# A change to a kernel

A Trainium2 kernel in raw Bass. Each change is traced through the code before it is run; then its result is given, and at the end why.

## The inputs

The reference program's inputs, by name, type and shape:

~~~text
L0_attn_x: float32 [4, 512, 128]
L0_attn_w_qkv: float32 [128, 384]
L0_attn_w_proj: float32 [128, 128]
L0_ffn_Wg: float32 [8, 128, 128]
L0_ffn_Wu: float32 [8, 128, 128]
L0_ffn_Wd: float32 [8, 128, 128]
L0_ffn_Wr: float32 [128, 8]
L0_ffn_temperature: float32 [1]
L1_attn_Wq: float32 [128, 128]
L1_attn_bq: float32 [128]
L1_attn_Wk: float32 [128, 128]
L1_attn_bk: float32 [128]
L1_attn_Wv: float32 [128, 128]
L1_attn_bv: float32 [128]
L1_attn_Wo: float32 [128, 128]
L1_attn_bo: float32 [128]
L1_ffn_router_w: float32 [32, 128]
L1_ffn_router_bias: float32 [32]
L1_ffn_gate_w: float32 [32, 128, 128]
L1_ffn_up_w: float32 [32, 128, 128]
L1_ffn_down_w: float32 [32, 128, 128]
L1_ffn_sgate_w: float32 [512, 128]
L1_ffn_sup_w: float32 [512, 128]
L1_ffn_sdown_w: float32 [128, 512]
~~~

## The kernel

This version passes the check below. Parts that the changes do not touch are left out, as marked.

~~~python
import math
from contextlib import ExitStack
import numpy as np
import concourse.bass as bass
from concourse import mybir
F32 = mybir.dt.float32
F32R = mybir.dt.float32r
U32 = mybir.dt.uint32
I32 = mybir.dt.int32
ALU = mybir.AluOpType
ACT = mybir.ActivationFunctionType
AX = mybir.AxisListType.X
P = 128
class Signal:
    def __init__(self, sem, step=1):
        self.sem, self.step, self.base = sem, step, 0
        self.inc = sem, step
    def __call__(self, n):
        return self.sem, self.base + n * self.step
    def ends(self, n):
        self.base += n * self.step
def build(nc, a, out):
    B, S, D = a["x"].shape
    T = B * S
    NT = T // P
    TB = S // P
    GW = 4 * P
    NG = T // GW
    PE, DVE, SCL, POOL, SP = nc.tensor, nc.vector, nc.scalar, nc.gpsimd, nc.sync
    with ExitStack() as ctx:
        def sb(name, shape, dt=F32, scope=ctx):
            return scope.enter_context(nc.sbuf_tensor(name, shape, dt))
        def signal(name, step=1):
            return Signal(ctx.enter_context(nc.semaphore(name)), step)
        banks = ctx.enter_context(nc.psum_tensor("banks", [P, 8, 512], F32))
        bank = [banks[:, n, :] for n in range(8)]
# ... lines 37 to 47 left out
        ones, before = sb("ones", [P, P]), sb("before", [P, P])
# ... lines 49 to 133 left out
        dve_chain, pool_chain = signal("dve_chain"), signal("pool_chain")
        links = {"dve": 0, "pool": 0}
        def DV(instruction):
            instruction.then_inc(*dve_chain.inc)
            links["dve"] += 1
            DVE.wait_ge(*dve_chain(links["dve"]))
# ... lines 140 to 143 left out
        def keep_busy(n, b):
            for _ in range(n):
                PE.matmul(b[:, 0:3 * D], ident[:, :], wqkv[:, :], start=True, stop=True)
        def keep_warm(n, b):
            for _ in range(n):
# ... lines 149 to 151 left out
        class Norm:
            def __init__(self, first, turn=None, order=None):
                self.first, self.turn, self.order = first, turn or range(first, first + NG), order or range(first, first + NG)
# ... lines 155 to 168 left out
            def normalise(self, g):
                DVE.wait_ge(*rstd_ready(self.order[g] + 1))
                if self.first:
                    DVE.wait_ge(*norms[self.first // NG - 1].transposed(g))
# ... lines 173 to 190 left out
        norms = [Norm(NG * n) for n in range(4)] + [Norm(16, (16, 17, 19, 21), (16, 17, 19, 20)), Norm(20, (18, 20, 22, 23), (18, 21, 22, 23))]
        x_high, x_low = sb("x_high", [P, T], F32R), sb("x_low", [P, T], F32R)
        class Expert:
            def __init__(self, name, scope=ctx):
                self.w = sb(f"w{name}", [P, 3, P], F32, scope)
                self.high, self.low = (sb(f"w_{n}{name}", [P, 2, P], F32R, scope) for n in ("high", "low"))
# ... lines 197 to 210 left out
        top = sb("top", [P, NT, 8])
# ... lines 212 to 214 left out
        class FFN0:
            E = 8
# ... lines 217 to 236 left out
            def route(n):
                lo, hi = FFN0.PARTS[n]
                ids, N = slice(4 * lo, 4 * hi), 4 * (hi - lo)
# ... lines 240 to 246 left out
                yield "read"
# ... lines 248 to 252 left out
                yield "powers"
# ... lines 254 to 257 left out
                yield "cubes"
                DV(DVE.tensor_reduce(out=total, in_=w, axis=AX, op=ALU.add))
                DVE.tensor_scalar(none, total, 1e-8, None, ALU.is_lt)
                for t in range(4 * lo, 4 * hi):
                    last = DVE.max(out=top[:, t, :], in_=r["d"][:, t, 0:8])
                DV(last)
                yield "zone"
                for t in range(4 * lo, 4 * hi):
                    last = DVE.max_index(out=topi[:, t, :], in_max=top[:, t, :], in_values=r["d"][:, t, 0:8])
                DV(last)
                DV(DVE.tensor_copy(topf[:, ids, 0:2], topi[:, ids, 0:2]))
                yield "best"
# ... lines 270 to 275 left out
                yield "two"
# ... lines 277 to 281 left out
                yield "weights"
        NE, TOPK, SHARED = 32, 4, 4
        ROWS = P // 2
        PAIRS_OF_TILES = (T * TOPK // ROWS + NE) // 2
        QUADS = PAIRS_OF_TILES // 4
        FIRST_TILES = (T * TOPK * (NG - 1) // NG - NE * (ROWS - 1)) // (8 * ROWS) * 8
        FIRST_PAIRS, FIRST_QUADS = FIRST_TILES // 2, FIRST_TILES // 8
        BACK_QUADS = (T * TOPK * (NG - 2) // NG + NE * (ROWS - 1) + 8 * ROWS - 1) // (8 * ROWS)
        HALF_QUADS = (T * TOPK * (NG - 2) // NG - NE * (ROWS - 1)) // (8 * ROWS)
        SLOT, GOAL_WEIGHT, WEIGHT = slice(D, D + TOPK), slice(D + TOPK, ROW), slice(D + 2 * TOPK, ROW)
# ... lines 292 to 303 left out
        def parts_of(flat):
            taken = [0]
            def part(*shape):
                start = taken[0]
                taken[0] += math.prod(shape)
                piece = flat[:, start:taken[0]]
# ... lines 310 to 315 stand in the diff
        tT_mm, t_ready, goal_ready, odd_ready = (signal(n) for n in ("tT_mm", "t_ready", "goal_ready", "odd_ready"))
        pair_mm, silu_ready, hr_ready, hrT_mm, hrT_ready = (signal(n) for n in ("pair_mm", "silu_ready", "hr_ready", "hrT_mm", "hrT_ready"))
        rows_mm, rows_out_ready = signal("rows_mm"), signal("rows_out_ready")
        back_loaded = [signal(f"back_loaded{g}", 16) for g in range(NG)]
# ... lines 320 to 326 left out
        sp_register = [SP.alloc_register(f"sp_row{n}") for n in range(16)]
        hot, product, mask = (r[n] for n in "bcd")
        def product3(ps, expert, n, cols):
            PE.matmul(ps, expert.high[:, n, :], x_high[:, cols], start=True, stop=False)
# ... lines 331 to 340 stand in the diff
                self.place, self.row_of = own_sb("place", [P, 4 * TOPK]), own_sb("row_of", [P, NG, 4 * TOPK], U32)
                self.taken, self.sums, self.start = own_sb("taken", [P, 2 * NE]), own_sb("sums", [P, 2, 2 * NE]), own_sb("start", [P, 2, NE])
                self.column, self.tiles_of, self.taken_row = own_sb("column", [32, 8]), own_sb("tiles_of", [32, 2, 32]), own_sb("taken_row", [P, NE])
                self.spread32 = product[0:32, :, :].rearrange("p t e -> p (t e)")[:, 0:3 * P].rearrange("p (c j) -> p c j", j=P)
                self.chosen = own_sb("chosen", [P, NE])
                self.within, self.opened = own_sb("within", [P, 2, 2, NE]), own_sb("opened", [P, 2, 2, NE])
                self.found, self.facts = own_sb("found", [P, 2, 3, 2, NE]), own_sb("facts", [P, 2, 4])
                self.power, self.whole = own_sb("power", [P, 4, TOPK]), own_sb("whole", [P, 4, TOPK])
                self.table = own_sb("table", [1, 2, 2, PAIRS_OF_TILES], I32)
                self.expert_at, self.spare_at, self.valid = (own_sb(n, [P, PAIRS_OF_TILES]) for n in ("expert_at", "spare_at", "valid"))
# ... lines 351 to 358 stand in the diff
                SCL.wait_ge(*self.norm.ready(g))
                SCL.copy(x_high[:, cols], xnT[:, cols]).then_inc(*x_high_ready.inc)
            def scalar_exp(self, g):
                SCL.wait_ge(*route_exp_in(self.ins + g + 1))
                SCL.activation(self.power[:, :, :], self.power[:, :, :], ACT.Tanh, scale=0.5).then_inc(*route_exp_done.inc)
            def pool_dispatch(self, g, power_after, other_after=None, other_norm=None):
                POOL.wait_ge(*rows_ready(g + 1))
# ... lines 366 to 372 left out
            def vector_group(self, g, updated):
                ts, ids = range(4 * g, 4 * g + 4), slice(4 * g, 4 * g + 4)
                self.norm.statistics(g, updated[g])
                yield "variance"
                self.norm.normalise(g)
                yield "normalised"
                power, whole = self.power[:, :, :], self.whole[:, :, :]
                logits = bank[7][:, 0:P].rearrange("p (t e) -> p t e", e=NE)
                DVE.wait_ge(*logits_done(self.splits + g + 1))
                for t in ts:
                    last = DVE.max(out=top[:, t, :], in_=logits[:, t - 4 * g, :])
                DV(last)
                DVE.tensor_tensor(power, top[:, ids, 0:TOPK], top[:, ids, 0:1].broadcast_to([P, 4, TOPK]), ALU.subtract).then_inc(*route_exp_in.inc)
                yield "scores"
                for t in ts:
                    last = DVE.max_index(out=topi[:, t, :], in_max=top[:, t, :], in_values=logits[:, t - 4 * g, :])
# ... lines 389 to 391 left out
                yield "top"
                hot4, product4 = (h[:, :, :].rearrange("p (t n) e -> p t n e", n=TOPK) for h in (hot, product))
                DV(DVE.tensor_tensor(hot4, iota_e[:, :].unsqueeze(1).unsqueeze(1).broadcast_to([P, 4, TOPK, NE]),
                                     experts.unsqueeze(3).broadcast_to([P, 4, TOPK, NE]), ALU.is_equal))
                yield "hot"
# ... lines 397 to 405 left out
                yield "counted"
                total = red["a"][:, ids]
                DVE.wait_ge(*route_exp_done(self.outs + g + 1))
# ... lines 409 to 415 left out
                yield "weights"
                DVE.wait_ge(*rank_mm(g + 1))
                rank = bank[7][:, P:2 * P].rearrange("p (t e) -> p t e", e=NE)
                DV(DVE.tensor_tensor(product4, hot4, rank.unsqueeze(2).broadcast_to([P, 4, TOPK, NE]), ALU.mult))
                DV(DVE.tensor_reduce(out=self.place[:, :], in_=product[:, :, :], axis=AX, op=ALU.add))
                DVE.scalar_tensor_tensor(out=self.row_of[:, g, :].rearrange("p (t n) -> p t n", n=TOPK), in0=experts, scalar=float(T),
                                         in1=self.place[:, :].rearrange("p (t n) -> p t n", n=TOPK),
                                         op0=ALU.mult, op1=ALU.add).then_inc(*rows_ready.inc)
                yield "rows"
            def vector_low(self, g):
                cols = slice(g * GW, (g + 1) * GW)
                DVE.wait_ge(*x_high_ready(self.splits + g + 1))
                DVE.tensor_tensor(x_low[:, cols], xnT[:, cols], x_high[:, cols], ALU.subtract).then_inc(*sorted_low_ready.inc)
            def tensor_logits(self, g):
                if g:
                    PE.wait_ge(*rows_ready(g))
# ... lines 432 to 434 left out
                for t in range(4):
                    cols = slice((4 * g + t) * P, (4 * g + t + 1) * P)
# ... lines 437 to 439 left out
            def tensor_rank(self, g):
                PE.wait_ge(*mask_ready(g + 1))
                rank = bank[7][:, P:2 * P]
                m = mask[:, 4 * g:4 * g + 4, :].rearrange("p t e -> p (t e)")
                PE.matmul(rank, before[:, :], m, start=True, stop=False, skip_group_check=True)
                if g:
                    PE.wait_ge(*rows_ready(g))
                    PE.matmul(rank, ones[:, :], self.so_far[:, g, :].unsqueeze(1).broadcast_to([P, 4, NE]),
                              start=False, stop=False, skip_group_check=True)
                for t in range(3):
                    last = PE.matmul(rank[:, (t + 1) * NE:P], ones[:, :], mask[:, 4 * g + t, :].unsqueeze(1).broadcast_to([P, 3 - t, NE]),
                                     start=False, stop=t == 2, skip_group_check=True)
                last.then_inc(*rank_mm.inc)
            def diagonal(self, pairs):
                return hot[:, :, :].rearrange("p t e -> p (t e)")[:, 0:6 * pairs].rearrange("p (h c j) -> p h c j", h=2, c=3)
            def vector_first_table(self):
                column, tiles_of, spread32 = self.column, self.tiles_of, self.spread32
                taken, sums, start = self.taken, self.sums, self.start
                ps = bank[5]
                DVE.wait_ge(*count_mm(1))
                DV(DVE.tensor_copy(column[:, 0:2], ps[0:32, 0:2]))
# ... lines 461 to 463 left out
                DV(DVE.tensor_reduce(out=column[:, 2:4], in_=tiles_of[:, :, :], axis=AX, op=ALU.add))
                DV(DVE.tensor_tensor(column[:, 3:4], column[:, 3:4], column[:, 2:3], ALU.subtract))
                DVE.tensor_tensor(spread32[:, 1:3, :], ones[0:32, :].unsqueeze(1).broadcast_to([32, 2, P]),
# ... lines 467 to 473 stand in the diff
                DV(DVE.tensor_scalar(taken[:, :], sums[:, 1, :], float(FIRST_TILES), None, ALU.min))
                DV(DVE.scalar_tensor_tensor(out=taken[:, :], in0=taken[:, :], scalar=sums[:, 1, NE:NE + 1], in1=sums[:, 0, :],
# ... lines 476 to 482 stand in the diff
                ps, pairs = bank[7], PAIRS_OF_TILES - FIRST_PAIRS
                DVE.wait_ge(*count_mm(2))
                DV(DVE.tensor_copy(column[:, 1:5:3], ps[0:32, 0:2]))
# ... lines 486 to 492 left out
                yield
                DVE.wait_ge(*upto_mm(2))
                DV(DVE.tensor_copy(sums[:, :, :], ps[:, 0:4 * NE].rearrange("p (v c) -> p v c", v=2)))
                DV(DVE.tensor_tensor(start[:, 0, :], sums[:, 0, NE:2 * NE], self.taken_row[:, :], ALU.subtract))
                self.vector_facts(ps, 3)
                self.vector_diagonal(pairs)
                yield
                self.vector_table_out(ps, 2, slice(FIRST_PAIRS, PAIRS_OF_TILES))
                yield
            def vector_facts(self, ps, facts_of_tile):
                within, opened, found, facts, sums, start = self.within, self.opened, self.found, self.facts, self.sums, self.start
                def all2(ap):
                    return ap.unsqueeze(1).broadcast_to([P, 2, 2, NE])
                DV(DVE.tensor_tensor(start[:, 1, :], start[:, 0, :], sums[:, 0, 0:NE], ALU.subtract))
                DVE.tensor_tensor(start[:, 1, :], start[:, 1, :], sums[:, 1, NE:2 * NE], ALU.add)
                own = own2[:, :].unsqueeze(2).unsqueeze(3).broadcast_to([P, 2, 2, NE])
                DVE.tensor_tensor(within[:, :, :, :], all2(sums[:, :, 0:NE]), own, ALU.is_le)
                DV(DVE.tensor_tensor(opened[:, :, :, :], all2(sums[:, :, NE:2 * NE]), own, ALU.is_le))
                DV(DVE.tensor_tensor(within[:, :, :, :], opened[:, :, :, :], within[:, :, :, :], ALU.subtract))
                DVE.tensor_tensor(found[:, :, 0, :, :], all2(iota_e[:, :].unsqueeze(1).broadcast_to([P, 2, NE])), within[:, :, :, :], ALU.mult)
                if facts_of_tile == 3:
                    DVE.tensor_tensor(found[:, :, 2, :, :], all2(ps[:, 4 * NE:5 * NE].unsqueeze(1).broadcast_to([P, 2, NE])), within[:, :, :, :], ALU.mult)
# ... lines 515 to 525 left out
            def vector_table_out(self, ps, nth, js):
                valid = self.valid[:, js]
                DVE.wait_ge(*spread_mm(nth))
                spread = ps[:, 0:6 * (js.stop - js.start)].rearrange("p (h c j) -> p h c j", h=2, c=3)
                DVE.tensor_copy(self.table[0:1, :, :, js], spread[0:1, :, 0:2, :].rearrange("o h c j -> o c h j"))
                DV(DVE.tensor_scalar(valid, spread[:, 0, 2, :], row64[:, 0:1], None, ALU.is_gt))
                DVE.scalar_tensor_tensor(out=self.expert_at[:, js], in0=spread[:, 0, 0, :], scalar=1.0, in1=valid, op0=ALU.add, op1=ALU.mult)
                DVE.scalar_tensor_tensor(out=self.spare_at[:, js], in0=spread[:, 0, 2, :], scalar=row64[:, 0:1], in1=spare[:, js],
                                         op0=ALU.is_le, op1=ALU.mult).then_inc(*table_ready.inc)
            def tensor_spread(self, ps, nth, pairs):
                PE.wait_ge(*spread_ready(nth))
                of_tile = self.diagonal(pairs).rearrange("p h c j -> p h (c j)")
                PE.matmul(ps[0:64, 0:6 * pairs], ones[:, 0:64], of_tile[:, :, :].rearrange("p h c -> p (h c)"), start=True, stop=True)
                PE.matmul(ps[64:P, 0:3 * pairs], ones[:, 0:64], of_tile[:, 1, :], start=True, stop=True).then_inc(*spread_mm.inc)
            def tensor_sums(self, ps):
# ... lines 541 to 547 stand in the diff
                PE.matmul(ps[0:32, 1:2], self.so_far[:, NG - 1, :], ones[:, 0:1], start=True, stop=True).then_inc(*count_mm.inc)
                yield
# ... lines 550 to 560 stand in the diff
                PE.wait_ge(*tiles_ready(2))
                self.tensor_sums(ps)
                PE.matmul(ps[:, P:P + NE], self.spread32[:, 0, :], ident[0:32, 0:32], start=True, stop=True).then_inc(*upto_mm.inc)
                yield
                self.tensor_spread(ps, 2, PAIRS_OF_TILES - FIRST_PAIRS)
                yield
# ... lines 567 to 582 left out
            def tensor_gate_up(self, s, experts, fresh=None):
                g, e = divmod(s - self.first, SHARED)
                q, cols = s % 2, slice(g * GW, (g + 1) * GW)
                if s > 1:
                    PE.wait_ge(*silu_done(s - 1))
                if fresh is not None:
# ... lines 589 to 595 left out
            def tensor_down(self, s, experts):
                g, e = divmod(s - self.first, SHARED)
                PE.wait_ge(*hidden_done(s + 1))
                if e == 0 and g > 1:
                    PE.wait_ge(*shared_added(g - 1))
# ... lines 601 to 607 stand in the diff
                last.then_inc(*down_done.inc)
            def tiles(self, room):
                own_sb, table = self.own_sb, self.table
# ... lines 611 to 621 left out
                late = range(self.now, self.steps)
# ... lines 623 to 635 left out
                def sync_engine():
# ... lines 637 to 643 left out
                    SP.wait_ge(*table_ready(1))
# ... lines 645 to 647 left out
                    for q in range(QUADS):
                        if q == HALF_QUADS:
                            SP.wait_ge(*third_dispatched(4 * TOPK))
                        if q == FIRST_QUADS:
                            SP.wait_ge(*table_ready(2))
# ... lines 653 to 663 left out
                        if q == 3 and self.following:
# ... lines 665 to 669 left out
                    if self.output is not None:
# ... lines 671 to 677 left out
                def pool_engine():
                    for q in range(QUADS):
                        if self.following and q in NORM_AT:
                            self.following.power(NORM_AT.index(q))
# ... lines 682 to 686 left out
                def scalar_engine():
                    expert = {}
                    def experts_of(q):
                        if q == FIRST_QUADS:
                            SCL.wait_ge(*table_ready(2))
# ... lines 692 to 702 left out
                    def silu(q):
                        SCL.wait_ge(*quad(pair_mm, q))
                        if q == 0:
                            SCL.wait_ge(*hidden_done(self.now))
# ... lines 707 to 709 left out
                    def evict_hT(q):
                        SCL.wait_ge(*quad(hrT_mm, q))
                        if q == 0:
                            SCL.wait_ge(*down_done(self.now))
# ... lines 714 to 717 left out
                    def load_last_rows(q):
                        if q == HALF_QUADS:
                            SCL.wait_ge(*third_dispatched(4 * TOPK))
                        if q == FIRST_QUADS:
                            SCL.wait_ge(*table_ready(2))
# ... lines 723 to 734 left out
                    SCL.wait_ge(*table_ready(1))
                    SCL.wait_ge(*routed.loaded(8))
                    odd_weights(0)
                    for n in range(QUADS):
# ... lines 739 to 744 left out
                        if self.following and SPLIT_AT <= n < SPLIT_AT + SHARED:
# ... lines 746 to 748 left out
                    for s in late:
                        self.scalar_shared(s)
                        if self.following and s - self.now in TURN_AT:
                            self.following.copy(TURN_AT.index(s - self.now))
                def vector_engine():
# ... lines 754 to 758 left out
                    def goals(q):
                        rows, js = tile[q % 3], slice(4 * q, 4 * q + 4)
                        DVE.wait_ge(*loaded(q))
                        DV(DVE.tensor_tensor(match[:, :, :], rows[:, :, SLOT], self.expert_at[:, js].unsqueeze(2).broadcast_to([P, 4, TOPK]), ALU.is_equal))
                        DV(DVE.tensor_tensor(both[:, :, :, :], rows[:, :, GOAL_WEIGHT].rearrange("p i (c n) -> p i c n", n=TOPK),
# ... lines 764 to 783 left out
                    next(self.rest_of_vector)
                    for n in range(QUADS):
                        hidden(n)
                        if n == 0:
                            next(self.rest_of_vector)
# ... lines 789 to 794 left out
                        if self.following and SPLIT_AT < n <= SPLIT_AT + SHARED:
# ... lines 796 to 798 left out
                    if self.following:
                        self.following.statistics(0, self.combined[0])
                    for s in late:
                        self.vector_shared(s)
                        g, e = divmod(s - self.first, SHARED)
                        if s == self.now:
                            self.vector_sum(1)
                        if self.following and s == self.now + 1:
                            self.following.statistics(1, self.combined[1])
                        if self.following and s == self.now + 3:
                            self.following.normalise(0)
                        if self.following and s == self.now + 5:
                            self.following.normalise(1)
# ... lines 812 to 814 left out
                def tensor_engine():
                    PE.wait_ge(*table_ready(1))
# ... lines 817 to 823 left out
                    def experts_of(q):
                        if q == FIRST_QUADS:
                            PE.wait_ge(*table_ready(2))
# ... lines 827 to 829 left out
                    def weights(q, i, h, cols):
# ... lines 831 to 833 left out
                    def gate_up_rows(q):
                        PE.wait_ge(*odd_ready(q + 1))
                        for i in range(4):
                            for h in range(2):
                                rows = slice(i * P + ROWS * h, i * P + ROWS * h + ROWS)
                                last = PE.matmul(pairs(q)[ROWS * h:ROWS * h + ROWS, i, :], t[q % 2][:, rows], weights(q, i, h, slice(0, 2 * P)),
# ... lines 840 to 846 left out
                    def down_rows(q):
                        PE.wait_ge(*quad(hrT_ready, q))
                        for i in range(4):
                            for h in range(2):
                                rows = slice(i * P + ROWS * h, i * P + ROWS * h + ROWS)
                                last = PE.matmul(bank[7][ROWS * h:ROWS * h + ROWS, i * P:(i + 1) * P], hT[q % 2][:, rows],
                                                 weights(q, i, h, slice(2 * P, 3 * P)), start=True, stop=True)
                        last.then_inc(*rows_mm.inc)
                    transposes(0)
                    next(self.rest_of_tensor)
                    experts_of(0)
                    for n in range(QUADS):
# ... lines 859 to 866 left out
                        if n == 0:
                            next(self.rest_of_tensor)
                        if n == 1:
                            PE.wait_ge(*table_ready(2))
# ... lines 871 to 879 left out
                    self.tensor_gate_up(late[0], kept, 8 if self.following else None)
                    for s in late:
                        if s + 1 in late:
                            self.tensor_gate_up(s + 1, kept, 8 if self.following and s + 1 < self.now + SHARED else None)
                        if self.following and s - self.now in TURN_AT:
                            self.following.transposes(TURN_AT.index(s - self.now))
# ... lines 886 to 890 left out
                tensor_engine()
                for s in (mask_ready, rank_mm, rows_ready, shared_added, combined, sorted_low_ready):
                    s.ends(NG)
# ... lines 894 to 899 stand in the diff
                for s in (goal_ready, odd_ready):
                    s.ends(QUADS)
                for s in (tT_mm, t_ready, pair_mm, silu_ready, hr_ready, hrT_mm, hrT_ready, rows_mm, rows_out_ready):
                    s.ends(QUADS)
                for p in range(3):
                    tile_loaded[p].ends(8 * len(range(p, QUADS, 3)))
                for p in range(6):
                    returned[p].ends(4 * len(range(p, QUADS, 6)))
                for s in back_loaded:
                    s.ends(1)
            def store(self, g):
                SP.wait_ge(*self.combined[g])
                SP.dma_start(self.output[:, 4 * g:4 * g + 4, :], x[:, 4 * g:4 * g + 4, :]).then_inc(*stored.inc)
# ... lines 913 to 931 left out
        def stage_ends(splits, steps, loaded, ins, outs):
            for s in (x_high_ready, logits_done):
                s.ends(splits)
            for s in (gate_done, up_done, down_done, silu_done, hidden_done):
                s.ends(steps)
            for s in (w_high_ready, w_low_ready):
                s.ends(sum(loaded))
            for n in range(2):
                expert_loaded[n].ends(loaded[n])
            route_exp_in.ends(ins)
            route_exp_done.ends(outs)
# ... lines 943 to 948 left out
        def low_part(expert, i, engine=POOL):
            engine.wait_ge(*w_high_ready(i + 1))
            engine.tensor_tensor(expert.low[:, :, :], expert.w[:, 0:2, :], expert.high[:, :, :], ALU.subtract).then_inc(*w_low_ready.inc)
        def ffn0(updated, outer, norm, srt=None, following=None):
# ... lines 953 to 955 left out
            experts = kept + [Expert(f"{n}_{name}", inner) for n in range(4, 12 if srt else 8)]
            ys = [sb(f"ys{p}_{name}", [P, GW], F32, inner) for p in range(2)]
            fresh = experts[0:8] if first else experts[4:12]
            known = 0 if first else 4
            rows, STEPS = FFN0.E, NG * FFN0.E
            steps = STEPS + (4 * SHARED if srt else 0)
            now = srt.now if srt else STEPS
            summed = [added(rows * (g + 1)) for g in range(NG)]
# ... lines 964 to 969 left out
            split_at = {3: 1, 9: 2, 11: 3} if first else {1: 1, 5: 2, 6: 3}
            low_at = {4: 1, 9: 2, 11: 3} if first else {2: 1, 5: 2, 6: 3}
            logits_at = {1: 1, 9: 2, 11: 3} if first else {1: 1, 5: 2, 6: 3}
# ... lines 973 to 979 stand in the diff
            def add(engine, s):
                g = s // rows
                xg = x[:, 4 * g:4 * g + 4, :]
                engine.wait_ge(*scaled_done(s + 1))
                if s % rows:
# ... lines 985 to 998 left out
            def pool_engine():
                def low(g):
                    cols = slice(g * GW, (g + 1) * GW)
# ... lines 1002 to 1005 left out
                low(0)
# ... lines 1007 to 1014 left out
                for s in range(POOL_ADDS):
                    for i in weights_at.get(s, ()):
# ... lines 1017 to 1020 left out
                    if s in low_at:
                        low(low_at[s])
                    if srt and s == rows - 1:
                        srt.norm.power(0)
                    for g in range(NG - 1):
                        if following and s == rows * (g + 1) + 1:
                            following.power(g)
# ... lines 1028 to 1031 left out
            def scalar_engine():
# ... lines 1033 to 1045 left out
                def scale(s):
                    g, e = divmod(s, rows)
                    if s in (0, rows, 2 * rows):
# ... lines 1049 to 1056 left out
                for s in range(now):
# ... lines 1058 to 1064 left out
                    for i in weights_at.get(s, ()):
# ... lines 1066 to 1068 left out
                    for g in following_at(s, "copy"):
                        following.copy(g)
# ... lines 1071 to 1082 left out
            def vector_engine():
                def split(g):
                    cols = slice(g * GW, (g + 1) * GW)
# ... lines 1086 to 1101 left out
                assert next(routes[0]) == "read"
                if not first:
                    norm.statistics(2, updated[2])
                for piece in ("powers", "cubes"):
                    assert next(routes[0]) == piece
                routed_at = {0: ((0, "zone"), (0, "best"), (0, "two")), 1: ((0, "weights"),), 3: ((1, "read"),),
                             5: ((1, "powers"), (1, "cubes")), 6: ((1, "zone"),), 7: ((1, "best"), (1, "two")), 8: ((1, "weights"),),
                             11: ((2, "read"),), 12: ((2, "powers"), (2, "cubes")), 13: ((2, "zone"),), 14: ((2, "best"), (2, "two")),
                             15: ((2, "weights"),)}
                if not first:
                    routed_at = {0: ((0, "zone"), (0, "best"), (0, "two")), 1: ((0, "weights"),), 2: ((1, "read"),), 3: ((1, "powers"),),
                                 4: ((1, "cubes"), (1, "zone")), 5: ((1, "best"),), 6: ((1, "two"),), 7: ((1, "weights"), (2, "read")),
                                 8: ((2, "powers"), (2, "cubes")), 9: ((2, "zone"),), 10: ((2, "best"), (2, "two")), 11: ((2, "weights"),)}
                pieces = [srt.vector_group(g, summed) for g in range(NG)] if srt else []
                tables = srt.vector_first_table() if srt else None
                if srt:
                    srt.rest_of_vector = srt.vector_rest_table()
                for s in range(now):
# ... lines 1120 to 1126 left out
                    for n, piece in routed_at.get(s, ()):
                        assert next(routes[n]) == piece
# ... lines 1129 to 1134 left out
                    for piece in Sorted.VECTOR[1:]:
                        for g in groups_at(s, piece):
                            assert next(pieces[g]) == piece
                    for g in groups_at(s, "low"):
# ... lines 1139 to 1146 stand in the diff
                        assert next(pieces[g]) == "variance"
                    for g in following_at(s, "statistics"):
                        following.statistics(g, summed[g])
                    for g in following_at(s, "normalised"):
# ... lines 1151 to 1156 stand in the diff
                def gate_up(s):
                    if s >= STEPS:
                        return srt.tensor_gate_up(s, experts[8:12], 4 if s < STEPS + SHARED else None)
                    g, e = divmod(s, rows)
                    q, cols = s % 2, slice(g * GW, (g + 1) * GW)
# ... lines 1162 to 1171 left out
                def down(s):
# ... lines 1173 to 1176 left out
                    keep_warm({9: 18}.get(s, 0) if srt else {6: 12}.get(s, 0), bank[4 + s % 2])
                    PE.wait_ge(*hidden_done(s + 1))
                    for j in range(4):
                        last = PE.matmul(bank[4 + s % 2][:, j * P:(j + 1) * P], hT[s % 2][:, j * P:(j + 1) * P], experts[s % rows].w[:, 2, :],
# ... lines 1181 to 1187 left out
                keep_warm(2, bank[5])
                if first:
                    PE.wait_ge(*route_loaded(2))
# ... lines 1191 to 1197 stand in the diff
                for s in range(now):
                    if s + 1 < now:
                        gate_up(s + 1)
# ... lines 1201 to 1204 left out
                    for g in following_at(s, "transposes"):
                        following.transposes(g)
# ... lines 1207 to 1210 left out
                    for g in groups_at(s, "rank"):
                        srt.tensor_rank(g)
                    if s == STEPS + Sorted.FIRST_TABLE[0]:
# ... lines 1214 to 1222 stand in the diff
            vector_engine()
            tensor_engine()
            inner.close()
            if srt:
                srt.tiles(down_done(STEPS))
            stage_ends(2 * NG if srt else NG, steps, (8, 4) if srt else (4, 4), 3 + (NG if srt else 0), 9 + (NG if srt else 0))
            x_low_ready.ends(NG)
            wtab_ready.ends(3)
            scaled_done.ends(STEPS)
            added.ends(STEPS)
# ... lines 1233 to 1236 left out
        HALF = [slice(0, 64), slice(64, P)]
# ... lines 1238 to 1240 left out
        def attn0(updated, scope, norm):
            def own(name, shape):
                return sb(name, shape, F32, scope)
# ... lines 1244 to 1250 left out
            NG4, MAXROWS = P // GH, slice(STACK, STACK + H)
            qS = sb("qS", [STACK + H, NG4, T], F32R, scope)
# ... lines 1253 to 1331 left out
            def item(i):
                k = PAIRS[i % NK]
                return i // NK, k, slice(32 * (k // 2), 32 * (k // 2) + 32)
# ... lines 1335 to 1342 left out
            def pool_engine():
                norm.power(NG - 1)
                attn0_constants()
                for b in range(B):
                    cols = slice(b * S, (b + 1) * S)
# ... lines 1348 to 1385 left out
            def scalar_engine():
                SCL.wait_ge(*smalls)
                for b in range(B):
                    if b == 2:
                        norm.copy(NG - 1)
                    cols = slice(b * S, (b + 1) * S)
# ... lines 1392 to 1395 left out
                def exp3(i):
                    b, k, _ = item(i)
# ... lines 1398 to 1440 left out
                def rows_of_maxima(b, half):
                    SCL.wait_ge(*mT_mm(2 * b + half + 1))
                    cols = slice(half * 2 * P, (half + 1) * 2 * P)
# ... lines 1444 to 1469 left out
            def vector_engine():
# ... lines 1471 to 1475 left out
                def sums(b, src, lm, ready):
# ... lines 1477 to 1479 left out
                def q_landmarks(b):
                    sums(b, qT, qlm, q_ready)
                def k_landmarks(b):
                    sums(b, kT, klm, k_ready).then_inc(*lm_sum.inc)
# ... lines 1484 to 1509 left out
                def max3(i):
                    b, k, _ = item(i)
# ... lines 1512 to 1620 left out
                for b in range(B + 1):
                    for piece, halves in enumerate(AHEAD[b]):
                        for i in halves:
                            maxima(i)
                        if b and piece == 0:
                            reciprocals(b - 1)
                        if b and piece == 1:
                            divide1(b - 1)
                        if b and piece == 3:
                            residual(b - 1)
            def tensor_engine():
                PE.wait_ge(*smalls)
                for b in range(B):
                    cols = slice(b * S, (b + 1) * S)
# ... lines 1635 to 1655 left out
                def scores3(i):
                    b, k, rows = item(i)
# ... lines 1658 to 1661 left out
                    PE.matmul(bank[i % 4][:, :], Qp(b, k)[rows], kT[rows, b * S:(b + 1) * S], start=True, stop=True).then_inc(*s3_mm.inc)
# ... lines 1663 to 1696 left out
                def values3(q):
                    PE.wait_ge(*e3t_ready(4 * q + 2))
                    PE.wait_ge(*e3t_ready(4 * q + 3))
                    for j in range(TB):
                        for i in range(4 * q, 4 * q + 4):
                            b, k, rows = item(i)
                            last = PE.matmul(bank[4 + q % 2][rows, 0:P], v_sb[:, b * TB + j, rows], E3T[i % 8][:, j * P:(j + 1) * P],
# ... lines 1704 to 1731 left out
                def scores1(i):
# ... lines 1733 to 1741 left out
                    rows = slice(b * S + t * P, b * S + (t + 1) * P)
                    for g in (2 * h, 2 * h + 1):
                        last = PE.matmul(bank[i % 2][:, (g % 2) * 4 * M:(g % 2 + 1) * 4 * M], qS[0:STACK, g, rows],
                                         KS[b][0:STACK, 4 * M * g:4 * M * (g + 1)], start=True, stop=True)
                    last.then_inc(*s1_mm.inc)
                for n in range(6):
                    for b in range(B):
# ... lines 1749 to 1752 left out
                        times(b, A[b], slice(0, TC), AA_mm)
                    for b in range(B):
# ... lines 1755 to 1757 left out
                        times(b, Q[b], slice(0, TC), QQ_mm)
# ... lines 1759 to 1804 left out
                def output(b):
# ... lines 1806 to 1818 left out
                for b in range(B + 1):
                    def ahead(piece):
                        for i in AHEAD[b][piece]:
# ... lines 1822 to 1848 left out
                    if b:
                        output(b - 1)
# ... lines 1851 to 1866 left out
            for signal_of_b in (q_mm, k_mm, v_mm, q_ready, k_ready, v_ready):
                signal_of_b.ends(B)
            res_done.ends(B)
            return done
        def attn1(earlier, outer, norm, srt):
# ... lines 1872 to 1886 left out
            sc_mm, mw_ready, ew_ready, ew_scaled = (signal(n) for n in ("sc_mm", "mw_ready", "ew_ready", "ew_scaled"))
            ewT_mm, ewT_ready, ov_mm, oT_ready, po_mm = (signal(n) for n in ("ewT_mm", "ewT_ready", "ov_mm", "oT_ready", "po_mm"))
            done = [res_done(b + 1) for b in range(B)]
# ... lines 1890 to 1896 stand in the diff
                earlier.pool_pair(2)
                srt.norm.power(0)
                norm.power(2)
# ... lines 1900 to 1904 left out
            def scalar_engine():
# ... lines 1906 to 1965 left out
                for s in range(now):
# ... lines 1967 to 1973 left out
            def vector_engine():
# ... lines 1975 to 1993 left out
                tables, srt.rest_of_vector = srt.vector_first_table(), srt.vector_rest_table()
                def routed_piece(b, piece):
                    assert next(pieces[b]) == piece
# ... lines 1997 to 2000 left out
                for b in range(B):
                    if b:
                        maximum(b, 0)
                        maximum(b, 1)
                        for piece in ("scores", "top"):
                            routed_piece(b - 1, piece)
# ... lines 2007 to 2009 left out
                        for piece in ("hot", "counted", "weights", "rows"):
                            routed_piece(b - 1, piece)
# ... lines 2012 to 2029 left out
                for s in range(now):
# ... lines 2031 to 2033 left out
                        srt.vector_shared_add(g - 1)
                    for piece in Sorted.VECTOR[1:]:
                        if s == LATE[piece]:
# ... lines 2037 to 2043 stand in the diff
                srt.vector_shared_add(1)
            def tensor_engine():
                PE.wait_ge(*smalls)
# ... lines 2047 to 2067 left out
                def scores(b, h):
                    PE.wait_ge(*q_ready(b + 1))
                    PE.wait_ge(*k_ready(b + 1))
                    for k, w in enumerate(HALVES[h]):
                        win = slice(w * 64, w * 64 + P)
# ... lines 2073 to 2089 left out
                def output(b):
# ... lines 2091 to 2100 left out
                tables, srt.rest_of_tensor = srt.tensor_first_table(), srt.tensor_rest_table()
# ... lines 2102 to 2104 left out
                for b in range(B):
# ... lines 2106 to 2126 left out
                    output(b)
# ... lines 2128 to 2133 left out
                for s in range(now):
                    if s < now - 1:
                        srt.tensor_gate_up(s + 1, kept)
                    if s == LATE["transposes"]:
                        srt.norm.transposes(LAST, 3)
                    if s == LATE["logits"]:
# ... lines 2140 to 2146 stand in the diff
                    srt.tensor_down(s, kept)
            pool_engine()
            scalar_engine()
            vector_engine()
# ... lines 2151 to 2154 left out
            stage_ends(NG, steps, (0, 0), NG, NG)
            for signal_of_b in (q_mm, k_mm, q_ready, k_ready, res_done):
                signal_of_b.ends(B)
            for signal_of_half in (v_mm, v_ready):
                signal_of_half.ends(2 * B)
        constants()
        with ExitStack() as scope:
            updated = ffn0([s(1) for s in x_loaded], scope, norms[0], following=norms[1])
        clear_sorted_rows(range(EARLY))
# ... lines 2164 to 2173 stand in the diff
            two.store(g)
        SP.wait_ge(*stored(NG))
_X = "x wqkv wproj Wr temp WrT rbias Wq Wk Wv Wo bq bk bv bo ffn0_w ffn1_w".split()
def kernel(**inputs):
# ... lines 2178 to 2183 left out
    rows = lambda w: w.reshape(4, P, w.shape[1])
    g0, u0, d0 = (i[f"L0_ffn_{n}"] for n in ("Wg", "Wu", "Wd"))
    g1 = _np.concatenate([t(rows(i["L1_ffn_sgate_w"])), t(i["L1_ffn_gate_w"])])
    u1 = _np.concatenate([t(rows(i["L1_ffn_sup_w"])), t(i["L1_ffn_up_w"])])
# ... lines 2188 to 2206 left out
~~~

## The check

Each version is built for the chip and then run in the instruction-level simulator with its race detector on. The run must end, and the outputs must be finite and agree with the reference within bounds. A version can fail by a data race, a semaphore race, a deadlock, NaN or inf, wrong values, a read of memory that it has not written, or a refusal by the build. The simulator fills memory that was never written with NaN and refuses most reads of bytes that still belong to an earlier tile.

## Change 1, to the kernel above

~~~diff
--- before.py
+++ after.py
@@ -310,6 +310,7 @@
                 return piece if len(shape) == 1 else piece.rearrange("p (a b) -> p a b", b=shape[1])
             return part
         mask_ready, rank_mm, rows_ready, dispatched = signal("mask_ready"), signal("rank_mm"), signal("rows_ready"), signal("dispatched", 16)
+        sums_read = signal("sums_read")
         count_mm, tiles_ready, upto_mm, spread_ready, spread_mm, table_ready = (
             signal(n) for n in ("count_mm", "tiles_ready", "upto_mm", "spread_ready", "spread_mm", "table_ready"))
         tile_loaded, returned = ([signal(f"{n}{p}", 16) for p in range(m)] for n, m in (("tile_loaded", 3), ("returned", 6)))
@@ -331,10 +332,11 @@
             PE.matmul(ps, expert.high[:, n, :], x_low[:, cols], start=False, stop=False)
             return PE.matmul(ps, expert.low[:, n, :], x_high[:, cols], start=False, stop=True)
         class Sorted:
-            def __init__(self, name, scope, norm, splits, steps, ins, outs, following, output=None):
+            def __init__(self, name, scope, norm, splits, steps, ins, outs, spread_home, following, output=None):
                 def own_sb(n, shape, dt=F32):
                     return sb(f"{n}_{name}", shape, dt, scope)
                 self.own_sb, self.scope, self.norm, self.following, self.output = own_sb, scope, norm, following, output
+                self.spread_home = spread_home
                 self.splits, self.first, self.steps, self.ins, self.outs = splits, steps, steps + 4 * SHARED, ins, outs
                 self.now = steps + 2 * SHARED
                 self.so_far = own_sb("so_far", [P, NG + 1, NE])
@@ -351,8 +353,7 @@
             VECTOR = ("variance", "normalised", "scores", "top", "hot", "counted", "weights", "rows")
             SOON = dict(variance=0, normalised=1, transposes=2, copy=3, logits=3, split=4, scores=4, top=4, hot=5, counted=5,
                         exp=5, rank=5, weights=6, rows=6, low=7)
-            FIRST_TABLE = (1, 2, 3)
-            SPREAD = dict(SOON, top=5, hot=6, counted=6, rank=6, weights=7, rows=7, low=9)
+            FIRST_TABLE = (1, 2, 6, 7)
             def scalar_split(self, g):
                 cols = slice(g * GW, (g + 1) * GW)
                 SCL.wait_ge(*up_done(self.first // NG * (g + 1)))
@@ -467,7 +468,9 @@
                                   column[:, 2:4].unsqueeze(2).broadcast_to([32, 2, P]), ALU.mult).then_inc(*tiles_ready.inc)
                 yield
                 DVE.wait_ge(*upto_mm(1))
-                DV(DVE.tensor_copy(sums[:, :, :], ps[:, 0:4 * NE].rearrange("p (v c) -> p v c", v=2)))
+                DVE.tensor_copy(sums[:, :, :], ps[:, 0:4 * NE].rearrange("p (v c) -> p v c", v=2)).then_inc(*sums_read.inc)
+                yield
+                DVE.wait_ge(*sums_read(1))
                 DV(DVE.tensor_copy(start[:, 0, :], sums[:, 0, NE:2 * NE]))
                 self.vector_facts(ps, 2)
                 self.vector_diagonal(FIRST_PAIRS)
@@ -476,7 +479,7 @@
                                             op0=ALU.subtract, op1=ALU.add))
                 DV(DVE.tensor_tensor(self.taken_row[:, :], taken[:, 0:NE], taken[:, NE:2 * NE], ALU.subtract))
                 yield
-                self.vector_table_out(ps, 1, slice(0, FIRST_PAIRS))
+                self.vector_table_out(self.spread_home, 1, slice(0, FIRST_PAIRS))
                 yield
             def vector_rest_table(self):
                 column, tiles_of, spread32, sums, start = self.column, self.tiles_of, self.spread32, self.sums, self.start
@@ -541,7 +544,7 @@
                 PE.matmul(ps[:, 0:64], self.spread32[:, 1, :], upto[:, :], start=True, stop=True)
                 PE.matmul(ps[:, 64:P], self.spread32[:, 2, :], upto[:, :], start=True, stop=False, skip_group_check=True)
                 return PE.matmul(ps[:, 64:P], self.spread32[:, 1, :], ones[0:32, 0:64], start=False, stop=True, skip_group_check=True)
-            def tensor_first_table(self):
+            def tensor_first_table(self, last_rows=None):
                 ps = bank[5]
                 PE.wait_ge(*rows_ready(NG - 1))
                 PE.matmul(ps[0:32, 0:1], self.so_far[:, NG - 2, :], ones[:, 0:1], start=True, stop=True)
@@ -550,11 +553,15 @@
                 PE.wait_ge(*tiles_ready(1))
                 self.tensor_sums(ps).then_inc(*upto_mm.inc)
                 yield
-                self.tensor_spread(ps, 1, FIRST_PAIRS)
+                yield
+                if last_rows is not None:
+                    PE.wait_ge(*last_rows)
+                self.tensor_spread(self.spread_home, 1, FIRST_PAIRS)
                 yield
             def tensor_rest_table(self):
                 ps = bank[7]
                 PE.wait_ge(*rows_ready(NG))
+                PE.wait_ge(*table_ready(1))
                 PE.matmul(ps[0:32, 0:1], self.so_far[:, NG, :], ones[:, 0:1], start=True, stop=True)
                 PE.matmul(ps[0:32, 1:2], self.taken_row[0:1, :], ones[0:1, 0:1], start=True, stop=True).then_inc(*count_mm.inc)
                 yield
@@ -601,7 +608,7 @@
                 elif e == 0 and self.first:
                     PE.wait_ge(*scaled_done(self.first - 1 + g))
                 if e == 0 and g == 1:
-                    PE.wait_ge(*table_ready(1))
+                    PE.wait_ge(*(sums_read(1) if self.first else table_ready(1)))
                 for j in range(4):
                     last = PE.matmul(bank[4 + g % 2][:, j * P:(j + 1) * P], hT[s % 2][:, j * P:(j + 1) * P], experts[e].w[:, 2, :],
                                      start=e == j == 0, stop=e == j == SHARED - 1, skip_group_check=True)
@@ -894,6 +901,7 @@
                 pair_added.ends(2)
                 for s in (count_mm, tiles_ready, upto_mm, spread_ready, spread_mm, table_ready):
                     s.ends(2)
+                sums_read.ends(1)
                 dispatched.ends(4 * TOPK * (NG - 2))
                 third_dispatched.ends(4 * TOPK)
                 last_dispatched.ends(4 * TOPK)
@@ -973,7 +981,7 @@
             scalar_route_at = {3: 1, 11: 2} if first else {2: 1, 7: 2}
             weights_at = {1: (4, 5), 2: (6, 7)} if first else {0: (0, 1), 1: (2, 3), 6: (4, 5), 7: (6, 7)}
             def groups_at(s, piece):
-                return [g for g in range(NG) if srt and s == rows * (g + 1) + (srt.SPREAD if g in (1, 2) else srt.SOON)[piece]]
+                return [g for g in range(NG) if srt and s == rows * (g + 1) + srt.SOON[piece]]
             FOLLOWING = [dict(statistics=1, normalised=6, transposes=8, copy=9)] + [dict(statistics=1, normalised=4, transposes=5, copy=6)] * 2
             def following_at(s, piece):
                 return [g for g in range(NG - 1) if following and s == rows * (g + 1) + FOLLOWING[g][piece]]
@@ -1139,8 +1147,6 @@
                         srt.vector_low(g)
                     if s - STEPS in Sorted.FIRST_TABLE:
                         next(tables)
-                    if srt and s == now - 1:
-                        next(srt.rest_of_vector)
                     if POOL_ADDS < s <= STEPS:
                         add(DVE, s - 1)
                     for g in groups_at(s, "variance"):
@@ -1151,6 +1157,7 @@
                         following.normalise(g)
                 if srt:
                     srt.vector_shared_add(1)
+                    next(srt.rest_of_vector)
                 else:
                     add(DVE, STEPS - 1)
             def tensor_engine():
@@ -1191,7 +1198,7 @@
                 FFN0.logits(0, norm)
                 norm.transposes(1)
                 keep_warm(3, bank[5])
-                tables = srt.tensor_first_table() if srt else None
+                tables = srt.tensor_first_table(rows_ready(NG)) if srt else None
                 if srt:
                     srt.rest_of_tensor = srt.tensor_rest_table()
                 gate_up(0)
@@ -1214,9 +1221,9 @@
                         PE.wait_ge(*scaled_done(STEPS))
                     if s - STEPS in Sorted.FIRST_TABLE:
                         next(tables)
-                    if srt and s == now - 1:
-                        next(srt.rest_of_tensor)
                     down(s)
+                if srt:
+                    next(srt.rest_of_tensor)
             sync_engine()
             pool_engine()
             scalar_engine()
@@ -1890,7 +1897,7 @@
             steps = 4 * SHARED
             LATE = dict(normalised=1, transposes=2, copy=2, logits=3, split=3, scores=3, top=4, hot=4, counted=4, exp=4, rank=5,
                         weights=5, rows=5, low=6)
-            FIRST_TABLE = (0, 1, 2)
+            FIRST_TABLE = {0: 1, 1: 2, 2: 1}
             now = srt.now
             LAST = B - 1
             def pool_engine():
@@ -2037,7 +2044,7 @@
                             routed_piece(LAST, piece)
                     if s == LATE["low"]:
                         srt.vector_low(LAST)
-                    if s in FIRST_TABLE:
+                    for _ in range(FIRST_TABLE.get(s, 0)):
                         next(tables)
                     if s == now - 1:
                         next(srt.rest_of_vector)
@@ -2140,7 +2147,7 @@
                         srt.tensor_logits(LAST)
                     if s == LATE["rank"]:
                         srt.tensor_rank(LAST)
-                    if s in FIRST_TABLE:
+                    for _ in range(FIRST_TABLE.get(s, 0)):
                         next(tables)
                     if s == now - 1:
                         next(srt.rest_of_tensor)
@@ -2164,10 +2171,10 @@
         with ExitStack() as scope:
             updated = attn0(updated, scope, norms[1])
         with ExitStack() as scope:
-            one = Sorted("0", scope, norms[3], NG, 32, 3, 9, norms[4])
+            one = Sorted("0", scope, norms[3], NG, 32, 3, 9, bank[7][:, 2 * P:4 * P], norms[4])
             ffn0(updated, scope, norms[2], srt=one)
         with ExitStack() as scope:
-            two = Sorted("1", scope, norms[5], 0, 0, 0, 0, None, out.rearrange("b (t p) d -> p (b t) d", p=P))
+            two = Sorted("1", scope, norms[5], 0, 0, 0, 0, bank[5], None, out.rearrange("b (t p) d -> p (b t) d", p=P))
             attn1(one, scope, norms[4], two)
         for g in (2, 3):
             two.vector_sum(g)
~~~

### Trace

1. Diff in order.
- New semaphore `sums_read`, step 1.
- `Sorted` gets `spread_home`.
- `FIRST_TABLE` (1,2,3) becomes (1,2,6,7), and `SPREAD` goes.
- `vector_first_table`: the `sums` copy increments `sums_read`, a yield is added, and table-out reads `spread_home`.
- `tensor_first_table`: bare yield, optional wait `last_rows`, spread into `spread_home`.
- `tensor_rest_table`: added wait `table_ready(1)`.
- `tensor_down`: at g==1 it waits `sums_read(1)` or `table_ready(1)`.
- `sums_read.ends(1)` in the tile stage.
- `groups_at` uses `SOON` for all groups.
- ffn0: the first step of both rest tables moves behind the loop.
- attn1: `FIRST_TABLE = {0: 1, 1: 2, 2: 1}` on both engines.
- Homes: `bank[7][:, 2 * P:4 * P]` for `one`, `bank[5]` for `two`.

2. Sizes. The printed code implies NG = 4 and T = 2048. FIRST_TILES = (6144 - 2016)//512*8 = 64, so FIRST_PAIRS = 32 and a spread is 6*32 = 192 columns. The home of `one` is 256 columns, 256 to 447 used. Logits hold 0 to 127 of bank 7 and rank 128 to 255. The output stays inside one 2 KiB bank. Partitions 64 to 127 are written for only 96 columns, which is h = 0. The all-partition reads use `spread[:, 0, ...]`, and h = 1 is read only on partition 0. No unwritten read arises.

3. Generator trips in ffn0 with STEPS = 32 and now = 40. `s - STEPS in Sorted.FIRST_TABLE` fires at s = 33, 34, 38, 39. DVE: 33 column, 34 `sums` copy, 38 facts, diagonal and taken, 39 table-out. PE: 33 counts, 34 sums, 38 bare yield, 39 spread. Four yields on each side meet four `next` calls. attn1: 1+2+1 = 4 on each side, at s = 0, 1, 2. No StopIteration. `FIRST_TABLE[0]` in the `scaled_done(STEPS)` line still reads the class tuple, giving s = 33.

4. Does the diagonal in `hot`, now at s = 38, clobber group 3's routing? `SOON` gives hot and counted at 37, weights and rows at 38. On DVE the pieces of `Sorted.VECTOR[1:]` come before `next(tables)` in the same trip, so `hot4` has been used. In the other direction, `spread32` lives in `product`, written at 33 and read by PE at 34. DVE waits `upto_mm(1)` at 34, before `product` is rewritten at 37 or later. Closed both ways. Whether a left-out Pool line reads `hot` is not printed.

5. Bank 5 in `one`. The sums sit there after 34, and `tensor_down(36)` (g = 1, e = 0) writes bank 4+1. It now waits `sums_read(1)`, incremented by the copy of `ps[:, 0:4 * NE]`. Does `vector_facts(ps, 2)` at 38 read bank 5 afterwards? Its printed PSUM read is under `if facts_of_tile == 3`. Lines 515 to 525 are left out. The printed part closes it, since the spread no longer goes to bank 5.

6. Bank 7 in `one` at s = 39. The spread's `start=True` clears written bits for the whole bank in its quadrants (the Trainium skill, PSUM page), and a bank shared by PE and DVE at one time would collide. `PE.wait_ge(*last_rows)` is `rows_ready(4)`. It is incremented by the DVE op that follows the rank reads, each of which went through `DV`, and the logits reads of "top" are earlier. No logits or rank accumulation is open: the last rank matmul was at 37. `rows_ready(NG)` is evaluated while base is 0, because `ends` runs only in `tiles`. Value 4 is right.

7. Next writer of bank 7: the rest table's count at column 0. PE waits `table_ready(1)`, incremented by the last DVE read of the spread. Does that increment cover the earlier `tensor_copy` and `expert_at` reads? The PSUM page states VectorE's queue is strict FIFO, and the VectorE page says the next op starts only once the pipe has emptied. The increment sits on the last of them, so these reads precede it.

8. `taken_row` is written at DVE 38 after `rows_ready(4)`, so the old `rows_ready(NG)` wait alone would not order PE's read of it. `table_ready(1)` comes from DVE 39, after the `DV` on `taken_row`. The read is covered. In `two`, `taken_row` is written at s = 1 and `table_ready(1)` comes at 2, while the rest step is at 7.

9. Deadlock question at the end of ffn0. PE 38: gate_up(39), bare yield, down(38). DVE 38: rows and diagonal, needing `rank_mm(4)` from PE 37 and the exp. PE 39: waits rows(4) and `spread_ready(1)`, both DVE 38; spread; then down(39), which needs hidden 39. DVE 39 does its hidden work from gate_up(39), already issued, then waits `spread_mm(1)`. After the loop DVE runs `vector_shared_add(1)`, needing downs already issued by PE, then waits `count_mm(2)`. PE after down(39) waits `table_ready(1)`, which DVE 39 gives without anything further from PE. There is no cycle. PE 36 waits `sums_read(1)`, given at DVE 34 after `upto_mm(1)` of PE 34.

10. attn1. `self.first` is 0, so down(4) waits `table_ready(1)`, given at DVE s = 2. The spread into `bank[5]` waits `spread_ready(1)`, which follows the DVE read of the sums. Downs 0 to 3 use bank 4. At s = 7 PE's new wait is already met. `last_rows` is None, and the home is not shared with rank.

11. `sums_read` counts: 1 in `one`, `ends(1)`, then target 2 in `two`. Only DVE increments it, and DVE itself waits for it, with the other wait on PE at 36 far ahead of the second increment through later handshakes such as `count_mm` and `table_ready`. No other increment can meet either wait.

12. Dropping `SPREAD` for groups 1 and 2. Example g = 1: scores and top at 20, hot and counted at 21 with PE rank at 21, weights and rows at 22, low at 23. Rank waits `mask_ready(2)`, and `weights` waits the exp at 21. FFN0's own routes, sharing `r["d"]`, end at s = 11. `vector_low(1)` waits `x_high_ready`, whose copy waits `up_done(16)`, so group 1's FFN0 products have finished with `x_low`. g = 2: rows at 30, before PE needs `rows_ready(3)` at 33. Ordered.

13. Moved rest step. DVE's `count_mm(2)` read and the `spread32` rewrite come after `spread_mm(1)`. The `hot` diagonal read by PE also ended before that. In `tiles` the remaining `next` calls keep their number and order. `spread_home` slices are ordinary PSUM operands of PE and DVE, legal for both, with one PSUM input per DVE op.

14. Weighing. No printed line opens a fault. The riskiest new access is the spread in bank 7 beside logits and rank. It is closed ahead by `PE.wait_ge(*last_rows)` and behind by `PE.wait_ge(*table_ready(1))`. What remains is another user of bank 7 or `hot` in left-out lines. The forecast is that the version passes.

Verdict before the run: it passes the check (chance of passing: 86 in 100).

### Result

The version passed the check. It also gave the right result on a Trainium2 chip.

## Why change 1 passed

A near version failed with a data race:

~~~text
RaceCondition: Single-core race (core 0)
WRITE(taken_row_0) without proper synchronization with prior op READ(taken_row_0) which is PE instruction #2552, but this WRITE is only synchronized with PE instructions through #2534.
Prior Instruction I-6866 :  PE Matmult out=[dt.float32@banks_set+3585:[[4096, 32], [1, 1]]] in=[dt.float32@ones_set:[[128, 1], [1, 1]], dt.float32@taken_row_0_set:[[32, 1], [1, 32]]] start_tensor_calc=True stop_tensor_calc=True tile_size=(32, 32) tile_position=(0, 0)  update:S[count_mm]++1
[cut]
~~~

From that version to this one:

~~~diff
--- before.py
+++ after.py
@@ -562,4 +562,5 @@
                 ps = bank[7]
                 PE.wait_ge(*rows_ready(NG))
+                PE.wait_ge(*table_ready(1))
                 PE.matmul(ps[0:32, 0:1], self.so_far[:, NG, :], ones[:, 0:1], start=True, stop=True)
                 PE.matmul(ps[0:32, 1:2], self.taken_row[0:1, :], ones[0:1, 0:1], start=True, stop=True).then_inc(*count_mm.inc)
@@ -1147,6 +1148,4 @@
                     if s - STEPS in Sorted.FIRST_TABLE:
                         next(tables)
-                    if srt and s == now - 1:
-                        next(srt.rest_of_vector)
                     if POOL_ADDS < s <= STEPS:
                         add(DVE, s - 1)
@@ -1159,4 +1158,5 @@
                 if srt:
                     srt.vector_shared_add(1)
+                    next(srt.rest_of_vector)
                 else:
                     add(DVE, STEPS - 1)
@@ -1222,7 +1222,7 @@
                     if s - STEPS in Sorted.FIRST_TABLE:
                         next(tables)
-                    if srt and s == now - 1:
-                        next(srt.rest_of_tensor)
                     down(s)
+                if srt:
+                    next(srt.rest_of_tensor)
             sync_engine()
             pool_engine()
~~~

The easiest break is PE's read of `taken_row` in `tensor_rest_table`. In `one`, DVE now runs the `next(tables)` step that writes it at s = 38. Group 3's `rows` piece, which raises `rows_ready` to 4, precedes it in the same trip. So `PE.wait_ge(*rows_ready(NG))` no longer covers the write. In the original kernel `FIRST_TABLE = (1, 2, 3)` put the write at s = 34, before `rows` at 38, and that wait sufficed.

The near version lacked `PE.wait_ge(*table_ready(1))`. Its message names the pair: the write of `taken_row_0` against PE's matmul read, with `update:S[count_mm]++1` and output at banks offset 3585 = 7*512 + 1, which is `ps[0:32, 1:2]` in bank 7. PE could read before DVE wrote. The spread's `spread_ready` wait evidently did not cover it, likely because its increment precedes the `taken` lines; that increment is not printed.

`table_ready` is incremented at the end of `vector_table_out`, after the `DV` on `taken_row`, so the added wait orders the read. The wait also orders PE's write into bank 7 after DVE's reads of the spread. The near diff also moves the rest step behind the loop on both engines, and neither edit was run alone. The moved read comes after `down(39)`, and `tensor_down` waits `hidden_done(s + 1)`. If DVE raises that in trip 39, in lines left out, the move orders the read as well. The rule, an engine needs a wait on the other's completion, is from the Trainium skill's architecture page and the message.

The trace in hindsight. The forecast was right, by the right cause. Step 8 decided it: `rows_ready(4)` alone would not order PE's read of `taken_row`, and `table_ready(1)` does. The near run confirms that hazard for a rest step still inside the loop, at s = 39 before `down(39)`.

Step 7 is overstated: "the next op starts only once the pipe has emptied". The VectorE page adds that "A next op that is not held starts earlier". Strict queue order and the increment on the last op carry the point.

Steps 4, 5 and 14 left open a left-out user of `hot`, or bank 5 or bank 7; the pass shows no fault of that kind in the simulator. The chip gave the right result in its run. The trace's sizes recount: 64 tiles, 32 pairs, 192 columns. Step 9's absence of a cycle is borne out by the run ending.

To carry over. When a producer step is moved later in its engine's order, check each consumer's wait: one signalled by an earlier step of that engine, here `rows_ready(NG)`, no longer covers the moved write, and the wait must be on a signal given after it.
